# Reworking the last inverse standard deviations: batch 14 moved to GpSimd, batch 15 and the tail chunk refined on VectorE from a ScalarE square root

A Trainium2 kernel in raw Bass, reviewed for correctness before it was run.

## The reference

~~~python
import numpy as np
import jax
import jax.numpy as jnp
def _softmax(x, axis=-1):
    return jax.nn.softmax(x, axis=axis)
def _gelu(x):
    return jax.nn.gelu(x, approximate=True)
def _silu(x):
    return jax.nn.silu(x)
def _sigmoid(x):
    return jax.nn.sigmoid(x)
def _layernorm(x, axis=-1, eps=1e-05):
    m = jnp.mean(x, axis=axis, keepdims=True)
    v = jnp.var(x, axis=axis, keepdims=True)
    return (x - m) / jnp.sqrt(v + eps)
def _scatter_add(tgt, idx, src, axis=0):
    return tgt.at[idx].add(src)
def _segment_sum(src, seg, n):
    return jax.ops.segment_sum(src, seg, n)
kernel_name = 'mk_adj_resnorm_d2_adj_r2_f76ee5'
def setup_inputs(seed: int=0):
    np.random.seed(seed)
    _w = jnp.asarray
    def _rec_inputs():
        import jax
        import jax.numpy as jnp
        _gk = jax.random.key(seed)
        x = 7.22e-05 + 1 * jax.random.normal(jax.random.fold_in(_gk, 1), (16, 512, 128), jnp.float32)
        _w = (1.0 + jnp.arange(512, dtype=jnp.float32)) ** (-0.5)
        _w = _w / _w.mean()
        _pij = jnp.clip(0.015625 * _w[:, None] * _w[None, :], 0.0, 1.0)
        _a = jax.random.uniform(jax.random.fold_in(_gk, 2), (16, 512, 512)) < _pij
        _af = _a.astype(jnp.float32)
        adj = _af
        _nm = jnp.ones((16, 512), dtype=bool)
        nodemask = jnp.where(_nm, 1.0, 0.0).astype(jnp.float32)
        return (x, adj, nodemask)
    x, adj, nodemask = _rec_inputs()
    def _L0_gnn_setup():
        import jax, jax.numpy as jnp
        import numpy as np
        B, N, D, C, L = (64, 256, 128, 128, 5)
        EDGE_P = 0.02
        def _gru_cell(m, h, w_ih, w_hh, b_ih, b_hh):
            gi = m @ w_ih.T + b_ih
            gh = h @ w_hh.T + b_hh
            i_r, i_z, i_n = jnp.split(gi, 3, axis=-1)
            h_r, h_z, h_n = jnp.split(gh, 3, axis=-1)
            r = jax.nn.sigmoid(i_r + h_r)
            z = jax.nn.sigmoid(i_z + h_z)
            n = jnp.tanh(i_n + r * h_n)
            return (1.0 - z) * n + z * h
        key = jax.random.key(seed)
        ks = jax.random.split(key, 8)
        x = jax.random.normal(ks[0], (B, N, D), dtype=jnp.float32)
        adj = (jax.random.uniform(ks[1], (B, N, N)) < EDGE_P).astype(jnp.float32)
        mask = jnp.ones((B, N), dtype=jnp.float32)
        s = 1.0 / np.sqrt(C).astype(np.float32)
        weight = jax.random.uniform(ks[2], (L, C, C), minval=-s, maxval=s, dtype=jnp.float32)
        w_ih = jax.random.uniform(ks[3], (3 * C, C), minval=-s, maxval=s, dtype=jnp.float32)
        w_hh = jax.random.uniform(ks[4], (3 * C, C), minval=-s, maxval=s, dtype=jnp.float32)
        b_ih = jax.random.uniform(ks[5], (3 * C,), minval=-s, maxval=s, dtype=jnp.float32)
        b_hh = jax.random.uniform(ks[6], (3 * C,), minval=-s, maxval=s, dtype=jnp.float32)
        return dict(x=x, adj=adj, mask=mask, weight=weight, w_ih=w_ih, w_hh=w_hh, b_ih=b_ih, b_hh=b_hh)
    _L0_gnn_all = _L0_gnn_setup()
    _L0_gnn_in = {k: v for k, v in _L0_gnn_all.items() if k in ('weight', 'w_ih', 'w_hh', 'b_ih', 'b_hh')}
    del _L0_gnn_all
    def _L1_gnn_setup():
        import jax, jax.numpy as jnp
        import numpy as np
        GROUPS = [list(range(25)), [0, 1, 2, 3, 4, 5, 6, 7, 8], [0, 9, 10, 11, 12, 13, 14], [6, 7, 8, 12, 13, 14], [3, 4, 5, 9, 10, 11]]
        B, N, D_IN, D_HID = (4096, 25, 128, 256)
        def _graph_conv(x, adj, W, b):
            n = adj.shape[-1]
            A = adj + jnp.eye(n, dtype=adj.dtype)
            deg = jnp.sum(A, axis=-1)
            deg_safe = jnp.where(deg == 0, 1.0, deg)
            dinv = jnp.where(deg == 0, 0.0, deg_safe ** (-0.5))
            norm_adj = dinv[:, :, None] * A * dinv[:, None, :]
            support = jnp.einsum('bnd,de->bne', x, W)
            out = jnp.einsum('bnm,bme->bne', norm_adj, support) + b
            return jax.nn.relu(out)
        key = jax.random.key(seed)
        ks = jax.random.split(key, 7)
        s1 = float(np.sqrt(6.0 / (D_IN + D_HID)))
        s2 = float(np.sqrt(6.0 / (D_HID + D_IN)))
        return {'x': jax.random.normal(ks[0], (B, N, D_IN), dtype=jnp.float32), 'adj': jax.random.uniform(ks[1], (B, N, N), dtype=jnp.float32), 'W1': jax.random.uniform(ks[2], (5, D_IN, D_HID), jnp.float32, -s1, s1), 'b1': jnp.zeros((5, D_HID), dtype=jnp.float32), 'W2': jax.random.uniform(ks[3], (5, D_HID, D_IN), jnp.float32, -s2, s2), 'b2': jnp.zeros((5, D_IN), dtype=jnp.float32), 'fusion_w': jnp.ones((5,), dtype=jnp.float32)}
    _L1_gnn_all = _L1_gnn_setup()
    _L1_gnn_in = {k: v for k, v in _L1_gnn_all.items() if k in ('W1', 'b1', 'W2', 'b2', 'fusion_w')}
    del _L1_gnn_all
    return {'x': x, 'adj': adj, 'nodemask': nodemask, 'L0_gnn_weight': _L0_gnn_in['weight'], 'L0_gnn_w_ih': _L0_gnn_in['w_ih'], 'L0_gnn_w_hh': _L0_gnn_in['w_hh'], 'L0_gnn_b_ih': _L0_gnn_in['b_ih'], 'L0_gnn_b_hh': _L0_gnn_in['b_hh'], 'L1_gnn_W1': _L1_gnn_in['W1'], 'L1_gnn_b1': _L1_gnn_in['b1'], 'L1_gnn_W2': _L1_gnn_in['W2'], 'L1_gnn_b2': _L1_gnn_in['b2'], 'L1_gnn_fusion_w': _L1_gnn_in['fusion_w']}
def reference(x, adj, nodemask, L0_gnn_weight, L0_gnn_w_ih, L0_gnn_w_hh, L0_gnn_b_ih, L0_gnn_b_hh, L1_gnn_W1, L1_gnn_b1, L1_gnn_W2, L1_gnn_b2, L1_gnn_fusion_w):
    import jax
    import jax.numpy as jnp
    def _L0_gnn_ref(x, adj, mask, weight, w_ih, w_hh, b_ih, b_hh):
        import jax, jax.numpy as jnp
        import numpy as np
        B, N, D, C, L = (64, 256, 128, 128, 5)
        EDGE_P = 0.02
        def _gru_cell(m, h, w_ih, w_hh, b_ih, b_hh):
            gi = m @ w_ih.T + b_ih
            gh = h @ w_hh.T + b_hh
            i_r, i_z, i_n = jnp.split(gi, 3, axis=-1)
            h_r, h_z, h_n = jnp.split(gh, 3, axis=-1)
            r = jax.nn.sigmoid(i_r + h_r)
            z = jax.nn.sigmoid(i_z + h_z)
            n = jnp.tanh(i_n + r * h_n)
            return (1.0 - z) * n + z * h
        A = (adj != 0).astype(x.dtype)
        h = x
        for l in range(weight.shape[0]):
            m = jnp.einsum('bnd,de->bne', h, weight[l])
            agg = jnp.einsum('bij,bid->bjd', A, m)
            h = _gru_cell(agg, h, w_ih, w_hh, b_ih, b_hh)
        return h * mask[..., None]
    def _L1_gnn_ref(x, adj, W1, b1, W2, b2, fusion_w):
        import jax, jax.numpy as jnp
        import numpy as np
        GROUPS = [list(range(25)), [0, 1, 2, 3, 4, 5, 6, 7, 8], [0, 9, 10, 11, 12, 13, 14], [6, 7, 8, 12, 13, 14], [3, 4, 5, 9, 10, 11]]
        B, N, D_IN, D_HID = (4096, 25, 128, 256)
        def _graph_conv(x, adj, W, b):
            n = adj.shape[-1]
            A = adj + jnp.eye(n, dtype=adj.dtype)
            deg = jnp.sum(A, axis=-1)
            deg_safe = jnp.where(deg == 0, 1.0, deg)
            dinv = jnp.where(deg == 0, 0.0, deg_safe ** (-0.5))
            norm_adj = dinv[:, :, None] * A * dinv[:, None, :]
            support = jnp.einsum('bnd,de->bne', x, W)
            out = jnp.einsum('bnm,bme->bne', norm_adj, support) + b
            return jax.nn.relu(out)
        norm_w = jax.nn.softmax(fusion_w)
        fused = jnp.zeros_like(x)
        for g, idx_list in enumerate(GROUPS):
            idx = jnp.asarray(idx_list)
            x_g = x[:, idx, :]
            adj_g = adj[:, idx][:, :, idx]
            h = _graph_conv(x_g, adj_g, W1[g], b1[g])
            out_g = _graph_conv(h, adj_g, W2[g], b2[g])
            fused = fused.at[:, idx, :].add(norm_w[g] * out_g)
        return fused
    x = _layernorm(x + _L0_gnn_ref(x, adj, nodemask, L0_gnn_weight, L0_gnn_w_ih, L0_gnn_w_hh, L0_gnn_b_ih, L0_gnn_b_hh), axis=-1)
    x = _layernorm(x + _L1_gnn_ref(x, adj, L1_gnn_W1, L1_gnn_b1, L1_gnn_W2, L1_gnn_b2, L1_gnn_fusion_w), axis=-1)
    return x
_drawn_inputs = setup_inputs
def setup_inputs(seed=0):
    import zlib
    import numpy as np
    out = dict(_drawn_inputs(seed))
    spreads = {'L1_gnn_b1': (0.0, 0.8), 'L1_gnn_b2': (0.0, 2.0), 'L1_gnn_fusion_w': (1.0, 0.6)}
    factors = {'L1_gnn_W1': 3.957, 'L1_gnn_W2': 3.175}
    for name, (base, spread) in spreads.items():
        noise = np.random.default_rng([zlib.crc32(name.encode()), seed]).standard_normal(out[name].shape)
        drawn = base * np.exp(spread * noise) if base else spread * noise
        out[name] = jnp.asarray(drawn.astype(out[name].dtype))
    for name, factor in factors.items():
        out[name] = (out[name] * factor).astype(out[name].dtype)
    return out
~~~

## The kernel before

This version passed the check below.

Parts that the change does not touch are left out, as marked.

~~~python
from contextlib import ExitStack
from math import e as EULER
import concourse.bass as bass
from concourse import mybir
ALU = mybir.AluOpType
ACT = mybir.ActivationFunctionType
AX_X = mybir.AxisListType.X
F32 = mybir.dt.float32
F16 = mybir.dt.float16
F8 = mybir.dt.float8e4
U32 = mybir.dt.uint32
P = 128
B, N, D = 16, 512, 128
L = 5
NI = N // P
K = B * L
GROUPS = [list(range(25)), [0, 1, 2, 3, 4, 5, 6, 7, 8], [0, 9, 10, 11, 12, 13, 14],
          [6, 7, 8, 12, 13, 14], [3, 4, 5, 9, 10, 11]]
G = len(GROUPS)
HID = 256
NH = HID // P
Q = 4
S = P // Q
NC = B // Q
EPS = 1e-5
WARM_UP = 6
WSCALE = 1024.0
UNSCALE = 1.0 / WSCALE
ROUNDS = [(0, 1, 2, 3),
# ... lines 30 to 43 left out
GRAPH = [g for turn in ROUNDS for g in turn]
LAYER = [GRAPH[:t].count(g) for t, g in enumerate(GRAPH)]
STEP_OF = {(g, l): t for t, (g, l) in enumerate(zip(GRAPH, LAYER))}
FIRST = [STEP_OF[b, 0] for b in range(B)]
FINAL = [STEP_OF[b, L - 1] for b in range(B)]
PREV = [STEP_OF[g, l - 1] if l else None for g, l in zip(GRAPH, LAYER)]
BY_DMA = E0 = 12
SPLIT = [l < L - 1 or g < BY_DMA for g, l in zip(GRAPH, LAYER)]
KEPT = [sum(SPLIT[:t + 1]) for t in range(K)]
TURNED = [3 if b < BY_DMA else 1 for b in range(B)]
SCALED = [t + (3 if b < BY_DMA else 2) for b, t in enumerate(TURNED)]
NEW_LAYER = [LAYER.index(l) for l in range(L)]
assert len(GRAPH) == K and FIRST == sorted(FIRST) and FINAL == sorted(FINAL)
assert all(t - p >= 4 for t, p in enumerate(PREV) if p is not None)
CAST_AT = {4: 5, 5: 6, 6: 11, 7: 15, 8: 19, 9: 23, 10: 27, 11: 36, 12: 46, 13: 49, 14: 51, 15: 53}
LOAD_A_AT = {4: 3, 5: 4, 6: 8, 7: 12, 8: 16, 9: 20, 10: 24, 11: 31, 12: 39, 13: 43, 14: 47, 15: 50}
LOAD_X_AT = {4: 2, 5: 3, 6: 9, 7: 15, 8: 25, 9: 28, 10: 34, 11: 37, 12: 44, 13: 46, 14: 48, 15: 51}
# ... lines 61 to 63 left out
TAIL = NC - 1
SLOT = [Q * sum(len(m) for m in GROUPS[1:g]) for g in range(1, G + 1)]
PACK = SLOT[-1]
WIDE = P + PACK
BATCH_AT = {"prep": (62, 0), "A01": (64, 0), "A2": (71, 1), "B0": (72, 0), "B1": (72, 1), "S": (73, 0),
            "T": (73, 1), "D": (74, 0), "sum": (75, 0)}
BATCH_MM = {n: i + 1 for i, n in enumerate(("selt", "bdd", "A01", "A2", "B0a", "B0b", "B1a", "B1b", "Sa", "Sb",
                                            "Ta", "Tb", "Da", "Db", "sum"))}
BATCH_EA = {n: i + 1 for i, n in enumerate(("selt", "A01", "A2", "B0a", "B0b", "B1a", "B1b", "Sa", "Sb",
                                            "Ta", "Tb", "Db"))}
BATCH_GP = {n: i + 1 for i, n in enumerate(("zero", "sel", "ge", "le", "br", "bda", "row"))}
EARLY = K - 2
assert E0 == Q * TAIL
COLS_OF = [slice(S if t >= K - Q else 0, N) for t in range(K)]
ROWS_OF = [S if max(m) >= S // 2 else S // 2 for m in GROUPS]
BIAS_ROW = len(GROUPS[0])
assert BIAS_ROW < S
LAST_BIAS_ROW = P - S + BIAS_ROW
assert ROWS_OF == [S] + [S // 2] * (G - 1)
COL = [sum(Q * r for r in ROWS_OF[:g]) for g in range(G + 1)]
def batch_stage(k, half):
    for name, at in BATCH_AT.items():
        if at == (k, half):
# ... lines 87 to 96 left out
def graph_net_kernel(nc, x, adj, nodemask, weight, w_ih, w_hh, b_ih, b_hh, W1, b1, W2, b2, fusion_w, out):
    ctx = ExitStack()
    with ctx:
        def sb(name, shape, dt):
            return ctx.enter_context(nc.sbuf_tensor(name, shape, dt))
        def pb(name, shape):
            return ctx.enter_context(nc.psum_tensor(name, shape, F32))
        def sem(name):
            return ctx.enter_context(nc.semaphore(name))
        A8 = sb("A8", [P, B, NI, N], F8)
        HT = sb("HT", [P, B, 2, N], F16)
        H = sb("H", [P, B, N], F32)
        AS = sb("AS", [P, 3, NI, N], F32)
        XS = sb("XS", [P, 3, NI, D], F32)
        XR = sb("XR", [P, 3, NI, D], F32)
        NAT = sb("NAT", [P, 2, 2, NI, D], F16)
        AG = sb("AG", [P, 2, 2, N], F16)
        Y = sb("Y", [P, 4, NI, D], F32)
        YM = sb("YM", [P, NI, D], F32)
        R = sb("R", [P, N], F32)
        Z = sb("Z", [P, N], F32)
        T = sb("T", [P, N], F32)
        ZH = sb("ZH", [P, N], F32)
        WC = sb("WC", [P, L, 2, 3, D], F16)
        WH = sb("WH", [P, 2, 3, D], F16)
        BRZ = sb("BRZ", [P, 2], F32)
        BHN = sb("BHN", [P, 1], F32)
        IDF = sb("IDF", [P, P], F32)
        I32 = sb("I32", [P, S], F32)
        rows_m, rows_i, rows_h, rows_1 = 0, B * NI, B * NI + 3, B * NI + 6
        ROWS = sb("ROWS", [rows_1 + G * NH, P], F32)
        COLS = sb("COLS", [P, rows_1 + G * NH], F32)
        MASK = COLS[:, 0:rows_i].rearrange("p (b i) -> p b i", b=B)
        BI = COLS[:, rows_i:rows_h]
        BH = COLS[:, rows_h:rows_1]
        B1 = COLS[:, rows_1:].rearrange("p (g j) -> p g j", g=G)
        ST = sb("ST", [P, NI, 6], F32)
        ZST = sb("ZST", [P, 6], F32)
        ZSTB = sb("ZSTB", [P, TAIL, 6], F32)
        MV = sb("MV", [P, 4 + NC, NI, 2], F32)
        VE = sb("VE", [P, 4 + NC, NI + 1], F32)
        RS = sb("RS", [P, 4 + NC, NI + 1], F32)
        NB = sb("NB", [P, 4, NI + 1], F32)
        NHALF = sb("NHALF", [P, G * NC], F32)
        ONE = sb("ONE", [P, 2], F32)
        EPSC = sb("EPSC", [P, 2], F32)
        SD = sb("SD", [P, 2, NI + 1], F32)
        BD = sb("BD", [P, G, NC, Q, S], F32)
        X1 = sb("X1", [P, NC, D], F32)
        CM = sb("CM", [P, G, S], F32)
        CMT = sb("CMT", [P, G, S], F32)
        FW = sb("FW", [P, G], F32)
        FX = sb("FX", [P, G], F32)
        EC = sb("EC", [P, G], F32)
        FS = sb("FS", [P, 4], F32)
        MS = sb("MS", [P, G], F32)
        DEG = sb("DEG", [P, 3, G * NC], F32)
        DG = [DEG[:, i, :] for i in range(3)]
        W1S = sb("W1S", [P, G, HID], F32)
        W2S = sb("W2S", [P, G, NH, D], F32)
        BDT = sb("BDT", [P, G, Q, S], F32)
        YT = sb("YT", [P, COL[G]], F32)
        H1 = sb("H1", [P, NH, G, P], F32)
        S2 = sb("S2", [P, G, D], F32)
        ZO = sb("ZO", [P, D], F32)
        scr = BD[:, :, :, :, :].rearrange("p g c q s -> p (g c q s)")
        WI = scr[:, 0:3 * D].rearrange("p (g e) -> p g e", g=3)
        WHS = scr[:, 3 * D:6 * D].rearrange("p (g e) -> p g e", g=3)
        WL = scr[:, 6 * D:11 * D].rearrange("p (l e) -> p l e", l=L)
        WT = scr[:, 11 * D:15 * D]
        WIT = WT[:, 0:3 * D]
        WLT = scr[:, 14 * D:19 * D].rearrange("p (l e) -> p l e", l=L)
        y_flat = Y[:, :, :, :].rearrange("p s i d -> p (s i d)")
        y_end = G * NC * S
        AM = y_flat[:, 0:y_end].rearrange("p (g c m) -> p g c m", g=G, c=NC)
        AT = y_flat[:, y_end:2 * y_end].rearrange("p (g c m) -> p g c m", g=G, c=NC)
        AB = y_flat[:, 2 * y_end:2 * y_end + NC * S].rearrange("p (c m) -> p c m", c=NC)
        AMF = y_flat[:, 0:y_end].rearrange("p (x m) -> p x m", m=S)
# ... lines 175 to 185 left out
        XE = as_flat[:, 0:D]
        RE = as_flat[:, D:2 * D]
        ZE = as_flat[:, 2 * D:3 * D]
        TE = as_flat[:, 3 * D:4 * D]
        ZHE = as_flat[:, 4 * D:5 * D]
        HE = as_flat[:, 5 * D:6 * D]
        YE = pA2[:, 0, 0:P]
        AGE = as_flat[:, 7 * D:8 * D].bitcast(F16).rearrange("p (h q n) -> p h q n", h=2, q=Q)
        HP = as_flat[:, 8 * D:9 * D].rearrange("p (q n) -> p q n", q=Q)
        ME = ONE[:, 1:2]
        def as_part(at, n):
            return as_flat[:, 9 * D + at:9 * D + at + n]
        YTB = as_part(0, TAIL * WIDE).rearrange("p (c x) -> p c x", c=TAIL)
        H1B = as_part(720, NH * TAIL * WIDE).rearrange("p (h c x) -> p h c x", h=NH, c=TAIL)
        STB = as_part(2160, TAIL * 2 * P).rearrange("p (c x) -> p c x", c=TAIL)
        S2B = as_part(2928, TAIL * 2 * D).rearrange("p (c j e) -> p c j e", c=TAIL, j=2)
        FUB = as_part(3696, TAIL * D).rearrange("p (c e) -> p c e", c=TAIL)
        BDD = as_part(4080, TAIL * P).rearrange("p (c x) -> p c x", c=TAIL)
        SELT = as_part(4464, P)
        BDA = as_part(2928, TAIL * WIDE).rearrange("p (c x) -> p c x", c=TAIL)
        SEL = as_part(720, P)
        GM = as_part(848, PACK)
        BR = as_part(976, PACK)
        RDB = as_part(0, TAIL * D)
# ... lines 210 to 213 left out
        LAST_BANKS = [pA2[:, 1, :], pC, pA2[:, 0, :], pC, pA2[:, 1, :], pR, pZ]
        LAST_PARTS = [slice(0, 3), slice(3, G)]
        FUT = pF[:, 0:D]
        BACK_BANKS = [pF] * (B - 1) + [pHN]
        AGC = pC[:, 0:S]
# ... lines 219 to 255 left out
        BD_STEPS = 4 + Q
# ... lines 257 to 288 left out
        f_var = sem("f_var")
        f_rs = sem("f_rs")
        f_sd = sem("f_sd")
        f_nb = sem("f_nb")
        f_sc = sem("f_sc")
        f_x1 = sem("f_x1")
        f_on = sem("f_on")
        f_dn = sem("f_dn")
        f_dv = sem("f_dv")
        c_mm = sem("c_mm")
        c_ea = sem("c_ea")
        g_mm = sem("g_mm")
        g_ea = sem("g_ea")
        g_gp = sem("g_gp")
        g_dv = sem("g_dv")
        g_fu = sem("g_fu")
        g_z = sem("g_z")
        g_rs = sem("g_rs")
        g_zo = sem("g_zo")
        z_v = sem("z_v")
        z_p = sem("z_p")
        z_o = sem("z_o")
        ld_e = sem("ld_e")
        e_ag = sem("e_ag")
        e_ac = sem("e_ac")
        e_hi = sem("e_hi")
        e_lo = sem("e_lo")
        e_mm = sem("e_mm")
        e_r = sem("e_r")
        e_z = sem("e_z")
        e_zh = sem("e_zh")
        e_t = sem("e_t")
        e_n = sem("e_n")
# ... lines 322 to 329 left out
        def _(sp):
# ... lines 331 to 360 left out
            def store_y(b):
# ... lines 362 to 367 left out
                if b != B - 2:
                    sp.wait_ge(f_on, b + 1 if b < B - 2 else b)
                if b < B - 1:
                    sp.dma_start(out[b, S:P, :], Y[S:P, b % 4, 0, :]).then_inc(st_y[b % 4], 16)
# ... lines 372 to 404 left out
                sp.wait_ge(st_y[slot], 32 * (B // 4))
            sp.wait_ge(st_z, 16 * NC)
        @block.gpsimd
        def _(pool):
            g_ = nc.gpsimd
            g_.memset(IDF[:, :], 0.0).then_inc(ident, 1)
            pool.wait_ge(ident, 1)
            g_.affine_select(out=IDF[:, :], in_=IDF[:, :], compare_op=ALU.not_equal, fill=1.0,
                             base=0, pattern=[[-1, P]], channel_multiplier=1).then_inc(ident, 1)
            g_.memset(ONE[:, :], 1.0).then_inc(consts, 1)
            g_.memset(EC[:, :], EULER)
            g_.memset(NHALF[:, :], -0.5)
            g_.memset(EPSC[:, 0:1], EPS * EPS)
            g_.memset(EPSC[:, 1:2], EPS)
            g_.memset(CM[:, :, :], 0.0).then_inc(masks0, 1)
            pool.wait_ge(masks0, 1)
            for g, members in enumerate(GROUPS):
                for run in runs_of(members):
                    last = g_.memset(CM[:, g, run[0]:run[-1] + 1], 1.0)
            last.then_inc(masks0, 1)
            def natural_lo(t):
                b = GRAPH[t]
                pool.wait_ge(nat_hi, b + 1)
                g_.tensor_tensor(NAT[:, t % 2, 1, :, :], XS[:, b % 3, :, :], NAT[:, t % 2, 0, :, :],
                                 ALU.subtract).then_inc(nat_lo, 1)
            def first_state(t):
                b = GRAPH[t]
                if t < 2:
                    pool.wait_ge(x_hi, t + 1)
                    pool.wait_ge(x_lo, t + 1)
                else:
                    pool.wait_ge(turn[t % 2], 16 * (t // 2))
                g_.tensor_tensor(H[:, b, :], HT[:, b, 0, :], HT[:, b, 1, :], ALU.add).then_inc(hm, 1)
            def kept_share(k):
                b = GRAPH[k]
# ... lines 440 to 446 left out
            def halves(b):
                if b > 0:
                    pool.wait_ge(f_y, b)
                pool.wait_ge(back_t[b % 2], 16 * (b // 2 + 1))
                g_.tensor_tensor(YM[:, :, :], y_halves(b)[:, 0], y_halves(b)[:, 1], ALU.add).then_inc(f_sum, 1)
            def state_lo(k):
                b = GRAPH[k]
                pool.wait_ge(h_hi, KEPT[k])
                g_.tensor_tensor(HT[:, b, 1, :], H[:, b, :], HT[:, b, 0, :], ALU.subtract).then_inc(h_lo, 1)
            def residual(b):
# ... lines 457 to 459 left out
                pool.wait_ge(ld_xr[b % 3], 16 * (b // 3 + 1))
                g_.tensor_tensor(Y[:, b % 4, :, :], YM[:, :, :], XR[:, b % 3, :, :], ALU.add).then_inc(f_y, 1)
            def inverse_root(b):
                w = b % 4
                if b >= 4:
                    pool.wait_ge(f_on, b - 3)
                if b < E0:
                    pool.wait_ge(f_mv, b + 1)
                    g_.tensor_scalar(VE[:, w, 0:NI], MV[:, w, :, 1], 1.0 + EPS, EPS * EPS, ALU.mult, ALU.add)
                    g_.tensor_scalar(VE[:, w, NI:NI + 1], MV[:, w, 0:1, 1], EPS, None, ALU.add).then_inc(f_sc, 1)
                    pool.wait_ge(f_sc, 3 * b + 1)
                    g_.tensor_tensor(RS[:, w, :], VE[:, w, :], NHALF[:, 0:NI + 1], ALU.pow).then_inc(f_sc, 1)
                    pool.wait_ge(f_sc, 3 * b + 2)
                    g_.tensor_tensor(VE[:, w, 0:NI], MV[:, w, :, 0], RS[:, w, 0:NI], ALU.mult)
                    g_.tensor_tensor(VE[:, w, NI:NI + 1], MV[:, w, 0:1, 0], RS[:, w, NI:NI + 1], ALU.mult).then_inc(f_sc, 1)
                    pool.wait_ge(f_sc, 3 * b + 3)
                    g_.tensor_scalar(NB[:, w, :], VE[:, w, :], -1.0, None, ALU.mult).then_inc(f_nb, 1)
                    return
                pool.wait_ge(f_var, b - E0 + 1)
                g_.tensor_tensor(RS[:, w, 0:NI], VE[:, w, 0:NI], NHALF[:, 0:NI], ALU.pow).then_inc(f_rs, 1)
            def inverse_roots_batch():
                pool.wait_ge(g_z, 3)
                g_.tensor_tensor(RS[:, 4:4 + TAIL, 0], VE[:, 4:4 + TAIL, 0], NHALF[:, 0:TAIL], ALU.pow).then_inc(g_rs, 1)
            def prepare_batch(k):
                at = [sum(len(m) for m in GROUPS[1:g]) for g in range(1, G + 1)]
# ... lines 485 to 503 left out
                elif 59 <= k < 61:
# ... lines 505 to 510 left out
                    if g == G - 1:
                        last.then_inc(g_gp, 1)
                        pool.wait_ge(g_gp, BATCH_GP["bda"])
                        rows = BD[:, 0, 0:TAIL, :, 0:len(GROUPS[0])].rearrange("p c q n -> p (c q) n")
                        g_.tensor_scalar(rows, rows, IDF[:, BIAS_ROW:BIAS_ROW + 1], None, ALU.add).then_inc(g_gp, 1)
                elif k == 57:
                    for g in range(1, G):
# ... lines 518 to 543 left out
            def early_root():
                pool.wait_ge(e_var, 3)
                g_.tensor_tensor(RS[:, 4 + TAIL, 1:2], VE[:, 4 + TAIL, 1:2], NHALF[:, 0:1], ALU.pow).then_inc(e_rs, 1)
            def normalise(b, blocks):
                w = b % 4
# ... lines 549 to 552 left out
            links = [0]
            def link(ins):
                links[0] += 1
                ins.then_inc(bd_p, 1)
# ... lines 557 to 610 left out
            for k in range(2, K):
# ... lines 612 to 635 left out
                    first_state(k + 2)
                for b in range(B):
                    if k == FINAL[b] + TURNED[b] and b < B - 2:
                        residual(b)
                    if k == FINAL[b] + SCALED[b] - 1 and b < E0:
                        inverse_root(b)
                prepare(k)
                prepare_batch(k)
            assert links[0] == BD_STEPS - 1
            residual(B - 2)
            pool.wait_ge(f_nb, E0 + 2)
            normalise(E0, range(2))
            normalise(E0 + 1, range(2))
            pool.wait_ge(f_rs, 3)
            normalise(B - 2, range(2))
        @block.tensor
        def _(pe):
            mm = nc.tensor.matmul
            tr = nc.tensor.transpose
            pe.wait_ge(ident, 2)
            for _ in range(WARM_UP):
                mm(pHN[:, 0:P], IDF[:, :], IDF[:, :], start=True, stop=True)
            def transpose_x(t, bank):
                pe.wait_ge(ld_x[t], 16)
                for i in range(NI):
# ... lines 661 to 774 left out
            def conv_a(c, bank):
# ... lines 776 to 778 left out
                mm(bank[:, COL[1]:COL[G]].rearrange("p (g q n) -> p g q n", g=G - 1, q=Q), X1[:, c, :],
                   BD[:, 1:G, c, :, 0:S // 2], start=True, stop=True).then_inc(c_mm, 1)
            def conv_b(part, bank):
                groups = LAST_PARTS[part]
                n = COL[groups.stop] - COL[groups.start]
# ... lines 784 to 809 left out
            def batch(stage):
# ... lines 811 to 827 left out
                elif stage in ("B0", "B1"):
                    h = int(stage[1])
                    pe.wait_ge(g_ea, BATCH_EA["B0a" if h else "A2"])
                    mm(wide[0], W1S[:, 0, h * P:(h + 1) * P], YTB[:, :, 0:P], start=True, stop=True).then_inc(g_mm, 1)
                    if h == 0:
# ... lines 833 to 951 left out
        def _(act):
# ... lines 953 to 997 left out
            def merged_hi(l, bank):
                act.wait_ge(wc_mm, l + 1)
                fn(WC[:, l, 0, :, :].rearrange("p g d -> p (g d)"), bank[:, 0:3 * D], ACT.Copy,
                   scale=WSCALE).then_inc(wc_hi, 1)
            def aggregated_hi(k):
                act.wait_ge(ag_mm, k + 1)
# ... lines 1004 to 1009 left out
            def reset_gate(k):
# ... lines 1011 to 1013 left out
                cs = COLS_OF[k]
                fn(R[:, cs], pR[:, cs], ACT.Sigmoid, bias=BRZ[:, 0:1], scale=UNSCALE).then_inc(sig_r, 1)
            def update_gate(k):
                act.wait_ge(z_mm, k + 1)
# ... lines 1018 to 1020 left out
                cs = COLS_OF[k]
                fn(Z[:, cs], pZ[:, cs], ACT.Sigmoid, bias=BRZ[:, 1:2], scale=UNSCALE).then_inc(sig_z, 1)
            def new_gate(k):
                act.wait_ge(u_v, k + 1)
                cs = COLS_OF[k]
                fn(pIN[:, cs], T[:, cs], ACT.Tanh, bias=BI[:, 2:3], scale=UNSCALE).then_inc(n_a, 1)
            def masked(b):
                act.wait_ge(f_mm, b - BY_DMA + 1)
# ... lines 1029 to 1032 left out
            def early_hi():
                act.wait_ge(e_ac, 1)
                fn(AGE[:, 0, Q - 1, :], AGC, ACT.Copy).then_inc(e_hi, 1)
            def early_gate(out, bank, bias, done):
                act.wait_ge(e_mm, 1)
                fn(out, bank, ACT.Sigmoid, bias=bias, scale=UNSCALE).then_inc(done, 1)
            def early_new():
                act.wait_ge(e_t, 2)
                fn(pINE, TE, ACT.Tanh, bias=BI[:, 2:3], scale=UNSCALE).then_inc(e_n, 1)
            def normalise(b, blocks=range(NI)):
                w = b % 4
                act.wait_ge(f_nb, b + 1 if b < B - 2 else b)
                if b < E0:
                    n = b % Q
                    fn(X1[S * n:S * n + S, b // Q, :], Y[0:S, w, 0, :], ACT.Identity,
                       bias=NB[0:S, w, NI:NI + 1], scale=RS[0:S, w, NI:NI + 1]).then_inc(f_x1, 1)
                    blocks = list(blocks)[1:] + [0]
                for i in blocks:
                    if b < E0 and i == 0:
                        act.wait_ge(f_x1, b + 1)
                    last = fn(Y[:, w, i, :], Y[:, w, i, :], ACT.Identity,
                              bias=NB[:, w, i:i + 1], scale=RS[:, w, i:i + 1])
                last.then_inc(f_on, 1)
            def read_a(c, bank):
                act.wait_ge(c_mm, 1)
                fn(YT[:, :], bank[:, 0:COL[G]], ACT.Copy).then_inc(c_ea, 1)
            def read_b(part, bank):
                act.wait_ge(c_mm, 2 + part)
                act.wait_ge(zero_p, 1)
                groups = LAST_PARTS[part]
                n = COL[groups.stop] - COL[groups.start]
                for g in range(groups.start, groups.stop):
                    for h in range(NH):
                        at = h * n + COL[g] - COL[groups.start]
                        last = fn(H1[:, h, g, :].rearrange("p (q n) -> p q n", n=S)[:, :, 0:ROWS_OF[g]],
                                  bank[:, at:at + COL[g + 1] - COL[g]].rearrange("p (q n) -> p q n", q=Q), ACT.Relu,
                                  bias=B1[:, g, h:h + 1])
                last.then_inc(c_ea, 1)
            def deviation(b):
                act.wait_ge(f_mv, b + 1)
                fn(SD[:, b % 2, 0:NI], MV[:, b % 4, :, 1], ACT.Sqrt, bias=EPSC[:, 0:1], scale=1.0 + EPS).then_inc(f_sd, 1)
            def deviation_z():
                act.wait_ge(z_v, 2)
                fn(SD[:, 0, NI:NI + 1], MV[:, 4 + TAIL, 0:1, 1], ACT.Sqrt, bias=EPSC[:, 1:2], scale=1.0).then_inc(z_p, 1)
            wide = [t[:, 0:TAIL * P].rearrange("p (c x) -> p c x", c=TAIL) for t in (pC, pF)]
            short = pF[:, 0:TAIL * PACK].rearrange("p (c x) -> p c x", c=TAIL)
            def batch(stage):
                if stage == "prep":
                    act.wait_ge(g_mm, BATCH_MM["selt"])
                    fn(SELT, pC[:, 0:P], ACT.Copy).then_inc(g_ea, 1)
                elif stage == "A01":
                    act.wait_ge(g_mm, BATCH_MM["A01"])
                    fn(YTB[:, 0:2, :].rearrange("p c x -> p (c x)"), pC[:, 0:2 * WIDE], ACT.Copy).then_inc(g_ea, 1)
                elif stage == "A2":
                    act.wait_ge(g_mm, BATCH_MM["A2"])
                    fn(YTB[:, 2, :], pC[:, 0:WIDE], ACT.Copy).then_inc(g_ea, 1)
                elif stage in ("B0", "B1"):
                    h = int(stage[1])
                    act.wait_ge(g_mm, BATCH_MM[stage + "a"])
                    act.wait_ge(g_dv, 1)
                    fn(H1B[:, h, :, 0:P], wide[0], ACT.Relu, bias=B1[:, 0, h:h + 1]).then_inc(g_ea, 1)
                    act.wait_ge(g_mm, BATCH_MM[stage + "b"])
                    for g in range(1, G):
# ... lines 1096 to 1113 left out
            for row, src in ((rows_i, b_ih.rearrange("(g p) -> g p", p=P)),
                             (rows_h, b_hh.rearrange("(g p) -> g p", p=P)),
                             (rows_m, nodemask.rearrange("b (i p) -> (b i) p", p=P)),
                             (rows_1, b1.rearrange("g (j p) -> (g j) p", p=P))):
                act.dma_start(ROWS[row:row + src.shape[0], :], src).then_inc(ld_r, 16)
            act.wait_ge(consts, 1)
            fn(FS[:, 3:4], ONE[:, 0:1], ACT.Sigmoid)
# ... lines 1121 to 1123 left out
            fn(WH[:, 0, :, :].rearrange("p g d -> p (g d)"), pA2[:, 1, 0:3 * D], ACT.Copy,
               scale=WSCALE).then_inc(wh_hi, 1)
            act.wait_ge(wi_t, 1)
            fn(WT, pIN[:, :], ACT.Copy).then_inc(wi_v, 1)
# ... lines 1128 to 1182 left out
            read_b(1, LAST_BANKS[2])
            fn(FS[:, 3:4], ONE[:, 0:1], ACT.Sqrt)
            def read_s(part):
                act.wait_ge(c_mm, 4 + part)
                groups = LAST_PARTS[part]
                n = (groups.stop - groups.start) * D
                fn(S2[0:LAST_BIAS_ROW, groups, :].rearrange("p g e -> p (g e)"),
                   LAST_BANKS[3 + part][0:LAST_BIAS_ROW, 0:n], ACT.Copy).then_inc(c_ea, 1)
            def read_d(part):
                act.wait_ge(c_mm, 6 + part)
                groups = LAST_PARTS[part]
                n = (groups.stop - groups.start) * D
                fn(H1[:, 0, groups, :].rearrange("p g e -> p (g e)"), LAST_BANKS[5 + part][:, 0:n],
                   ACT.Relu).then_inc(c_ea, 1)
            act.wait_ge(b2_v, 1)
            read_s(0)
            normalise(E0 + 1, range(2, NI))
            deviation(B - 2)
            read_s(1)
            read_d(0)
            read_d(1)
            deviation(B - 1)
            normalise(B - 1, range(2, NI))
            deviation_z()
            act.wait_ge(z_o, 1)
            act.dma_start(out[E0:B, 0:S, :], ZO[:, :]).then_inc(st_z, 16)
        @block.vector
        def _(dve):
            v = nc.vector
            links = [0]
            def link(ins):
                links[0] += 1
                ins.then_inc(chain, 1)
                dve.wait_ge(chain, links[0])
            def transposed_lo(t, bank):
                dve.wait_ge(x_hi, t + 1)
                v.tensor_tensor(HT[:, t, 1, :], bank[:, :], HT[:, t, 0, :], ALU.subtract).then_inc(x_lo, 1)
            def split_lo(dst_hi, dst_lo, bank):
                return v.scalar_tensor_tensor(out=dst_lo, in0=bank[:, 0:3 * D].rearrange("p (g d) -> p g d", g=3),
                                              scalar=WSCALE, in1=dst_hi, op0=ALU.mult, op1=ALU.subtract)
            def merged_lo(l, bank):
# ... lines 1224 to 1238 left out
            def candidate(k):
                cs = COLS_OF[k]
                dve.wait_ge(sig_r, k + 1)
                v.scalar_tensor_tensor(out=T[:, cs], in0=pHN[:, cs], scalar=BHN[:, 0:1], in1=R[:, cs],
                                       op0=ALU.add, op1=ALU.mult).then_inc(t_v, 1)
                dve.wait_ge(t_v, k + 1)
                dve.wait_ge(in_mm, k + 1)
                v.tensor_tensor(T[:, cs], pIN[:, cs], T[:, cs], ALU.add).then_inc(u_v, 1)
            def new_state(k):
                cs = COLS_OF[k]
# ... lines 1249 to 1257 left out
            def early_candidate():
                dve.wait_ge(e_r, 1)
                dve.wait_ge(e_mm, 2)
                v.scalar_tensor_tensor(out=TE, in0=pHNE, scalar=BHN[:, 0:1], in1=RE,
                                       op0=ALU.add, op1=ALU.mult).then_inc(e_t, 1)
                dve.wait_ge(e_t, 1)
                v.tensor_tensor(TE, pINE, TE, ALU.add).then_inc(e_t, 1)
            def early_state():
                dve.wait_ge(e_n, 1)
# ... lines 1267 to 1271 left out
            def early_stats():
                dve.wait_ge(e_tr, 1)
                dve.wait_ge(ld_e, 16)
                v.scalar_tensor_tensor(out=YE, in0=pA2[:, 0, 0:P], scalar=ME, in1=XE,
                                       op0=ALU.mult, op1=ALU.add).then_inc(e_y, 1)
                dve.wait_ge(e_y, 1)
                v.bn_stats(ZST[:, :], YE).then_inc(e_var, 1)
                dve.wait_ge(e_var, 1)
                v.bn_aggr(MV[:, 4 + TAIL, 1, :], ZST[:, :]).then_inc(e_var, 1)
                dve.wait_ge(e_var, 2)
                v.tensor_scalar(VE[:, 4 + TAIL, 1:2], MV[:, 4 + TAIL, 1:2, 1], EPS, None, ALU.add).then_inc(e_var, 1)
            def early_x():
                dve.wait_ge(e_rs, 1)
                v.tensor_scalar(X1[:, TAIL, :], YE, MV[:, 4 + TAIL, 1, 0:1], RS[:, 4 + TAIL, 1:2],
                                ALU.subtract, ALU.mult).then_inc(e_x, 1)
            def masked(b):
                if b < BY_DMA:
                    dve.wait_ge(f_sum, b + 1)
                    src = YM[:, :, :]
                else:
                    dve.wait_ge(f_mm, b - BY_DMA + 1)
                    dve.wait_ge(f_y, b)
# ... lines 1294 to 1296 left out
                dve.wait_ge(f_y, b + 1)
                for i in range(NI):
                    last = v.bn_stats(ST[:, i, :], Y[:, b % 4, i, :])
                last.then_inc(f_st, 1)
            def variances(b):
                w = b % 4
                dve.wait_ge(f_st, b + 1)
                if b >= 4:
                    dve.wait_ge(f_nb, b - 3)
                for i in range(NI):
                    last = v.bn_aggr(MV[:, w, i, :], ST[:, i, :])
                last.then_inc(f_mv, 1)
                if E0 <= b < B - 2:
                    dve.wait_ge(f_mv, b + 1)
                    v.tensor_scalar(VE[:, w, 0:NI], MV[:, w, :, 1], 1.0 + EPS, EPS * EPS, ALU.mult, ALU.add)\
                        .then_inc(f_var, 1)
            def stats(b):
                if b > 0:
                    dve.wait_ge(f_mv, b)
                stats_of_rows(b)
                variances(b)
            def scales(b):
                w = b % 4
                dve.wait_ge(f_rs, b - E0 + 1)
                v.scalar_tensor_tensor(out=NB[:, w, 0:NI], in0=MV[:, w, :, 0], scalar=-1.0, in1=RS[:, w, 0:NI],
                                       op0=ALU.mult, op1=ALU.mult).then_inc(f_nb, 1)
            def inverse(b):
                dve.wait_ge(f_sd, b - B + 3)
                dve.wait_ge(f_on, b - 3)
                v.reciprocal(RS[:, b % 4, 0:NI], SD[:, b % 2, 0:NI]).then_inc(f_rs, 1)
            def normalise(b, blocks):
                w = b % 4
                dve.wait_ge(f_rs, b - E0 + 1)
                for i in blocks:
                    last = v.tensor_scalar(Y[:, w, i, :], Y[:, w, i, :], MV[:, w, i, 0:1], RS[:, w, i:i + 1],
                                           ALU.subtract, ALU.mult)
                last.then_inc(f_dv, 1)
            def masked_residual(b):
                dve.wait_ge(f_mm, b - BY_DMA + 1)
                dve.wait_ge(st_y[b % 4], 32 * (b // 4))
                dve.wait_ge(ld_xr[b % 3], 16 * (b // 3 + 1))
                for i in range(NI):
                    last = v.scalar_tensor_tensor(out=Y[:, b % 4, i, :], in0=BACK_BANKS[b][:, i * P:(i + 1) * P],
                                                  scalar=MASK[:, b, i:i + 1], in1=XR[:, b % 3, i, :],
                                                  op0=ALU.mult, op1=ALU.add)
                last.then_inc(f_y, 1)
            def softmax_shift():
                dve.wait_ge(ld_f, 16)
                link(v.tensor_reduce(FS[:, 1:2], FW[:, :], AX_X, ALU.max))
                v.tensor_scalar(FX[:, :], FW[:, :], FS[:, 1:2], None, ALU.subtract).then_inc(fw_x, 1)
            def softmax_scale():
# ... lines 1348 to 1405 left out
            def batch_matrices():
# ... lines 1407 to 1412 left out
                link(v.tensor_tensor(STB[:, :, WIDE:WIDE + G - 1],
                                     pC[:, None, P + 1:P + G].to_broadcast([P, TAIL, G - 1]),
                                     FW[:, None, 1:G].to_broadcast([P, TAIL, G - 1]), ALU.mult))
                v.tensor_tensor(blocks, blocks, BR[:, None, :].to_broadcast([P, TAIL, PACK]), ALU.add).then_inc(g_dv, 1)
            def batch_first():
                dve.wait_ge(g_mm, BATCH_MM["Da"])
                v.scalar_tensor_tensor(out=FUB[:, :, :], in0=wide[0], scalar=0.0, in1=X1[:, 0:TAIL, :],
                                       op0=ALU.max, op1=ALU.add).then_inc(g_fu, 1)
            def batch_sum():
                dve.wait_ge(g_mm, BATCH_MM["sum"])
                dve.wait_ge(g_fu, 1)
                v.tensor_tensor(FUB[:, :, :], wide[1], FUB[:, :, :], ALU.add).then_inc(g_fu, 1)
                dve.wait_ge(g_fu, 2)
                for c in range(TAIL):
# ... lines 1427 to 1429 left out
                for c in range(TAIL):
                    last = v.bn_aggr(MV[:, 4 + c, 0, :], ZSTB[:, c, :])
                last.then_inc(g_z, 1)
                dve.wait_ge(g_z, 2)
                v.tensor_scalar(VE[:, 4:4 + TAIL, 0], MV[:, 4:4 + TAIL, 0, 1], EPS, None, ALU.add).then_inc(g_z, 1)
            def batch_normalise():
                dve.wait_ge(g_rs, 1)
                for c in range(TAIL):
                    last = v.tensor_scalar(FUB[:, c, :], FUB[:, c, :], MV[:, 4 + c, 0, 0:1], RS[:, 4 + c, 0:1],
                                           ALU.subtract, ALU.mult)
                last.then_inc(g_zo, 1)
            def stats_z():
                dve.wait_ge(c_mm, 8)
                v.bn_stats(ZST[:, :], FUT).then_inc(z_v, 1)
                dve.wait_ge(z_v, 1)
                v.bn_aggr(MV[:, 4 + TAIL, 0, :], ZST[:, :]).then_inc(z_v, 1)
            def normalise_z():
                dve.wait_ge(z_p, 1)
                v.reciprocal(RS[:, 4 + TAIL, 0:1], SD[:, 0, NI:NI + 1]).then_inc(z_v, 1)
                dve.wait_ge(z_v, 3)
                v.tensor_scalar(ZO[:, :], FUT, MV[:, 4 + TAIL, 0, 0:1], RS[:, 4 + TAIL, 0:1],
                                ALU.subtract, ALU.mult).then_inc(z_o, 1)
            transposed_lo(0, pF)
            dve.wait_ge(wh_hi, 1)
            split_lo(WH[:, 0, :, :], WH[:, 1, :, :], pA2[:, 1, :]).then_inc(wh_lo, 1)
            cast_first(0)
            cast_first(1)
            cast_first(2)
            cast_first(3)
            merged_lo(0, pIN)
            dve.wait_ge(cols_t, 1)
            link(v.tensor_copy(COLS[:, :], pC[:, 0:COLS.shape[1]]))
            v.tensor_tensor(BRZ[:, :], BI[:, 0:2], BH[:, 0:2], ALU.add)
            v.tensor_scalar(BHN[:, :], BH[:, 2:3], WSCALE, None, ALU.mult).then_inc(cols_v, 1)
            aggregated_lo(0)
# ... lines 1465 to 1469 left out
            for k in range(1, K):
# ... lines 1471 to 1483 left out
                if k == EARLY:
                    early_stats()
                    dve.wait_ge(f_mv, E0)
                    stats_of_rows(E0)
                    early_x()
# ... lines 1489 to 1510 left out
                for b in range(B):
                    if k == FINAL[b] + TURNED[b] and b < E0:
                        masked(b)
                    if k == FINAL[b] + TURNED[b] + 1 and b < E0:
                        if b < BY_DMA:
                            stats_of_rows(b)
                        else:
                            stats(b)
                if k == EARLY - 1:
                    early_candidate()
                if k == EARLY:
                    variances(E0)
                prepare(k)
            masked(B - 2)
            scales(E0 + 1)
            new_state(K - 1)
            stats(B - 2)
            masked_residual(B - 1)
            dve.wait_ge(f_mv, B - 1)
            stats_of_rows(B - 1)
            inverse(B - 2)
            variances(B - 1)
            inverse(B - 1)
            scales(B - 1)
            normalise(B - 1, range(2))
            stats_z()
            normalise(B - 2, range(2, NI))
            normalise_z()
_INS = ['x', 'adj', 'nodemask', 'L0_gnn_weight', 'L0_gnn_w_ih', 'L0_gnn_w_hh', 'L0_gnn_b_ih', 'L0_gnn_b_hh',
        'L1_gnn_W1', 'L1_gnn_b1', 'L1_gnn_W2', 'L1_gnn_b2', 'L1_gnn_fusion_w']
def kernel(**inputs):
    import numpy as _np
    import concourse.bacc as _bacc
    from concourse.bass_utils import run_bass_kernel_spmd as _run
    nc = _bacc.Bacc("TRN2", target_bir_lowering=False, num_devices=1)
    arrays, args = {}, []
    for name in _INS:
        a = _np.ascontiguousarray(inputs[name])
        arrays[f"in_{name}_dram"] = a
        args.append(nc.dram_tensor(f"in_{name}_dram", a.shape, mybir.dt.from_np(a.dtype), kind="ExternalInput").ap())
    args.append(nc.dram_tensor("out_dram", (B, N, D), F32, kind="ExternalOutput").ap())
# ... lines 1552 to 1555 left out
~~~

## The change

The last three layernorm scales no longer rest on ScalarE's approximate square root alone. Batch 14 takes the GpSimd `pow` path that batches 12 and 13 already use. For batch 15 and the tail chunk, ScalarE produces half the deviation, and VectorE combines it with a quarter of the variance in one Heron step before the reciprocal. This shortens ScalarE's tail by one root and removes the `z_p` semaphore.

~~~diff
--- before.py
+++ after.py
@@ -139,9 +139,9 @@
         NB = sb("NB", [P, 4, NI + 1], F32)
         NHALF = sb("NHALF", [P, G * NC], F32)
         ONE = sb("ONE", [P, 2], F32)
         EPSC = sb("EPSC", [P, 2], F32)
-        SD = sb("SD", [P, 2, NI + 1], F32)
+        SD = sb("SD", [P, NI + 1], F32)
         BD = sb("BD", [P, G, NC, Q, S], F32)
         X1 = sb("X1", [P, NC, D], F32)
         CM = sb("CM", [P, G, S], F32)
         CMT = sb("CMT", [P, G, S], F32)
@@ -305,9 +305,8 @@
         g_z = sem("g_z")
         g_rs = sem("g_rs")
         g_zo = sem("g_zo")
         z_v = sem("z_v")
-        z_p = sem("z_p")
         z_o = sem("z_o")
         ld_e = sem("ld_e")
         e_ag = sem("e_ag")
         e_ac = sem("e_ac")
@@ -413,10 +412,10 @@
                              base=0, pattern=[[-1, P]], channel_multiplier=1).then_inc(ident, 1)
             g_.memset(ONE[:, :], 1.0).then_inc(consts, 1)
             g_.memset(EC[:, :], EULER)
             g_.memset(NHALF[:, :], -0.5)
-            g_.memset(EPSC[:, 0:1], EPS * EPS)
-            g_.memset(EPSC[:, 1:2], EPS)
+            g_.memset(EPSC[:, 0:1], EPS * EPS / 4)
+            g_.memset(EPSC[:, 1:2], EPS / 4)
             g_.memset(CM[:, :, :], 0.0).then_inc(masks0, 1)
             pool.wait_ge(masks0, 1)
             for g, members in enumerate(GROUPS):
                 for run in runs_of(members):
@@ -644,8 +643,9 @@
             assert links[0] == BD_STEPS - 1
             residual(B - 2)
             pool.wait_ge(f_nb, E0 + 2)
             normalise(E0, range(2))
+            inverse_root(B - 2)
             normalise(E0 + 1, range(2))
             pool.wait_ge(f_rs, 3)
             normalise(B - 2, range(2))
         @block.tensor
@@ -1067,14 +1067,14 @@
                         last = fn(H1[:, h, g, :].rearrange("p (q n) -> p q n", n=S)[:, :, 0:ROWS_OF[g]],
                                   bank[:, at:at + COL[g + 1] - COL[g]].rearrange("p (q n) -> p q n", q=Q), ACT.Relu,
                                   bias=B1[:, g, h:h + 1])
                 last.then_inc(c_ea, 1)
-            def deviation(b):
-                act.wait_ge(f_mv, b + 1)
-                fn(SD[:, b % 2, 0:NI], MV[:, b % 4, :, 1], ACT.Sqrt, bias=EPSC[:, 0:1], scale=1.0 + EPS).then_inc(f_sd, 1)
-            def deviation_z():
+            def root():
+                act.wait_ge(f_mv, B)
+                fn(SD[:, 0:NI], MV[:, (B - 1) % 4, :, 1], ACT.Sqrt, bias=EPSC[:, 0:1], scale=(1.0 + EPS) / 4).then_inc(f_sd, 1)
+            def root_z():
                 act.wait_ge(z_v, 2)
-                fn(SD[:, 0, NI:NI + 1], MV[:, 4 + TAIL, 0:1, 1], ACT.Sqrt, bias=EPSC[:, 1:2], scale=1.0).then_inc(z_p, 1)
+                fn(SD[:, NI:NI + 1], MV[:, 4 + TAIL, 0:1, 1], ACT.Sqrt, bias=EPSC[:, 1:2], scale=0.25).then_inc(f_sd, 1)
             wide = [t[:, 0:TAIL * P].rearrange("p (c x) -> p c x", c=TAIL) for t in (pC, pF)]
             short = pF[:, 0:TAIL * PACK].rearrange("p (c x) -> p c x", c=TAIL)
             def batch(stage):
                 if stage == "prep":
@@ -1196,15 +1196,14 @@
                    ACT.Relu).then_inc(c_ea, 1)
             act.wait_ge(b2_v, 1)
             read_s(0)
             normalise(E0 + 1, range(2, NI))
-            deviation(B - 2)
             read_s(1)
             read_d(0)
             read_d(1)
-            deviation(B - 1)
+            root()
             normalise(B - 1, range(2, NI))
-            deviation_z()
+            root_z()
             act.wait_ge(z_o, 1)
             act.dma_start(out[E0:B, 0:S, :], ZO[:, :]).then_inc(st_z, 16)
         @block.vector
         def _(dve):
@@ -1305,12 +1304,13 @@
                     dve.wait_ge(f_nb, b - 3)
                 for i in range(NI):
                     last = v.bn_aggr(MV[:, w, i, :], ST[:, i, :])
                 last.then_inc(f_mv, 1)
-                if E0 <= b < B - 2:
+                if b >= E0:
+                    part = 1 if b < B - 1 else 4
                     dve.wait_ge(f_mv, b + 1)
-                    v.tensor_scalar(VE[:, w, 0:NI], MV[:, w, :, 1], 1.0 + EPS, EPS * EPS, ALU.mult, ALU.add)\
-                        .then_inc(f_var, 1)
+                    v.tensor_scalar(VE[:, w, 0:NI], MV[:, w, :, 1], (1.0 + EPS) / part, EPS * EPS / part,
+                                    ALU.mult, ALU.add).then_inc(f_var, 1)
             def stats(b):
                 if b > 0:
                     dve.wait_ge(f_mv, b)
                 stats_of_rows(b)
@@ -1319,12 +1319,20 @@
                 w = b % 4
                 dve.wait_ge(f_rs, b - E0 + 1)
                 v.scalar_tensor_tensor(out=NB[:, w, 0:NI], in0=MV[:, w, :, 0], scalar=-1.0, in1=RS[:, w, 0:NI],
                                        op0=ALU.mult, op1=ALU.mult).then_inc(f_nb, 1)
-            def inverse(b):
-                dve.wait_ge(f_sd, b - B + 3)
-                dve.wait_ge(f_on, b - 3)
-                v.reciprocal(RS[:, b % 4, 0:NI], SD[:, b % 2, 0:NI]).then_inc(f_rs, 1)
+            def inverse(out, half, quarter):
+                for i in range(out.shape[1]):
+                    h = half[:, i:i + 1]
+                    last = v.tensor_scalar(out[:, i:i + 1], quarter[:, i:i + 1], h, h, ALU.mult, ALU.add)
+                link(last)
+                return v.reciprocal(out, out)
+            def inverse_root():
+                w = (B - 1) % 4
+                dve.wait_ge(f_var, Q)
+                dve.wait_ge(f_sd, 1)
+                dve.wait_ge(f_on, B - Q)
+                inverse(RS[:, w, 0:NI], SD[:, 0:NI], VE[:, w, 0:NI]).then_inc(f_rs, 1)
             def normalise(b, blocks):
                 w = b % 4
                 dve.wait_ge(f_rs, b - E0 + 1)
                 for i in blocks:
@@ -1442,12 +1450,15 @@
                 dve.wait_ge(c_mm, 8)
                 v.bn_stats(ZST[:, :], FUT).then_inc(z_v, 1)
                 dve.wait_ge(z_v, 1)
                 v.bn_aggr(MV[:, 4 + TAIL, 0, :], ZST[:, :]).then_inc(z_v, 1)
+                dve.wait_ge(z_v, 2)
+                v.tensor_scalar(VE[:, 4 + TAIL, 0:1], MV[:, 4 + TAIL, 0:1, 1], 0.25, EPS / 4, ALU.mult, ALU.add)\
+                    .then_inc(z_v, 1)
             def normalise_z():
-                dve.wait_ge(z_p, 1)
-                v.reciprocal(RS[:, 4 + TAIL, 0:1], SD[:, 0, NI:NI + 1]).then_inc(z_v, 1)
                 dve.wait_ge(z_v, 3)
+                dve.wait_ge(f_sd, 2)
+                link(inverse(RS[:, 4 + TAIL, 0:1], SD[:, NI:NI + 1], VE[:, 4 + TAIL, 0:1]))
                 v.tensor_scalar(ZO[:, :], FUT, MV[:, 4 + TAIL, 0, 0:1], RS[:, 4 + TAIL, 0:1],
                                 ALU.subtract, ALU.mult).then_inc(z_o, 1)
             transposed_lo(0, pF)
             dve.wait_ge(wh_hi, 1)
@@ -1527,11 +1538,10 @@
             stats(B - 2)
             masked_residual(B - 1)
             dve.wait_ge(f_mv, B - 1)
             stats_of_rows(B - 1)
-            inverse(B - 2)
             variances(B - 1)
-            inverse(B - 1)
+            inverse_root()
             scales(B - 1)
             normalise(B - 1, range(2))
             stats_z()
             normalise(B - 2, range(2, NI))
~~~

## The check

The check is the build for the chip, then a run in the instruction-level simulator with its race detector on. The run must end, and the outputs must be finite and agree with the reference within bounds. The ways it can end:

A. it passes
B. a data race: two accesses to the same memory (SBUF, PSUM or DRAM) that nothing orders, a PSUM bank conflict among them
C. a semaphore race: a wait that different increments can meet, or an increment or clear that is not ordered with a wait and can change what the wait sees
D. deadlock or hang: instructions wait on each other for ever, whether the build finds the cycle, the simulator stops, or the run times out
E. NaN or inf turns up in an output or on the way
F. wrong values: finite, but they differ from the reference by more than the check allows
G. a read of memory that was never written or still holds another tile's data, or an access out of bounds
H. the build refuses the kernel: no space, an operand or instruction that the hardware rules do not allow, or a check of the builder such as low-precision accumulation
I. the chip stops the program with an error

## The review, before the run

**Numerics of `inverse` (highest risk).** Let V = (1+EPS)·var + EPS², and s = √V.
- `root()` uses scale `(1.0 + EPS) / 4` and bias `EPS * EPS / 4`, so `half` is h = s/2.
- `variances(15)` uses `part = 4`, so `quarter` is q = V/4 = s²/4.
- Heron's step from these operands is q/h + h = s/2 + s/2 = s, whose reciprocal is the wanted scale.
- The code writes `v.tensor_scalar(out[:, i:i + 1], quarter[:, i:i + 1], h, h, ALU.mult, ALU.add)`. That is q·h + h = (s/2)(1 + s²/4), which equals s only when V = 4.

The rows are x (variance about 1) plus a bounded GRU state, so V should be well under 4. For V = 1.4, s = 1.183, h = 0.592 and q = 0.35. The code gets 0.799, so RS is 1.25 where 0.845 is right, about 48% too large.

The wrong RS reaches these places:
- It reaches `scales(B - 1)`, ScalarE's `normalise(B - 1, range(2, NI))` and VectorE's `normalise(B - 1, range(2))`, which cover `out[15, 32:]`.
- `root_z` and `normalise_z` use the same helper with 0.25 and `EPS / 4`, so the `ZO` rows `out[12:16, 0:32]` are also mis-scaled unless their variance happens to be 4.
- The values stay finite. No later instruction compensates.

**`f_rs` (second risk).** Increments 1 and 2 come from GpSimd for batches 12 and 13.
- Increment 3 moves from VectorE to GpSimd's `inverse_root(B - 2)`, while 4 stays on VectorE.
- VectorE's `inverse_root` waits on `f_var` 4, `f_sd` 1 and `f_on` 12. None of these follows GpSimd's third increment.
- GpSimd's `pool.wait_ge(f_rs, 3)` could therefore be met by 1, 2 and VectorE's increment while its own `pow` is still in flight.
- By time, the `pow` should land well before, since VectorE still has batch 15's residual, statistics and a ScalarE round trip to do.
- A strict happens-before detector could still call this a semaphore race. It is the main alternative outcome. `scales(B - 1)` needs all four increments and is safe.

**`f_var`.** It now counts batches 12 to 15 as 1 to 4, all from VectorE. GpSimd waits for 14-12+1 = 3 and VectorE for `Q` = 4. These match.

**`f_sd`.** Only ScalarE increments it: `root` gives 1 and `root_z` gives 2. The VectorE waits are 1 and 2.

**`z_v`.** bn_stats gives 1, bn_aggr 2 and the quarter variance 3, all on VectorE. `root_z` waits for 2 and `normalise_z` for 3.

**RS and VE reuse.**
- RS slot 2 is rewritten after `f_on` 11, once ScalarE finished batch 10. Slot 3 is rewritten after `f_on` 12, which covers batch 11.
- `variances` waits `f_nb` 11 and 12 before rewriting VE slots 2 and 3, so GpSimd's earlier use is over.
- Tail slot 7 uses column 0; `early_stats` used column 1.

**Same-engine read after write.** The Trainium skill's page "VectorE: DVE Perf Modes" says drain alone does not make this safe. `link(last)` puts a `chain` wait before `v.reciprocal(out, out)`. `normalise_z` links the reciprocal before using RS. `scales(B - 1)` and `normalise(B - 1)` wait on `f_rs` 4.

**Shapes.** SD is [P, 5], with 0:4 and 4:5 written once each. The operands are [P, 1] fp32 columns and both pointer scalars share a dtype. No read precedes its write.

**Deadlock.** GpSimd's new wait on `f_var` 3 depends on VectorE's `stats(B - 2)`, which needs GpSimd's earlier `residual(B - 2)`. There is no cycle.

**`EPSC`.** It is rescaled consistently for both of its visible readers.

Least trust: the operator pair in `inverse`.

Chances: A 2%, B 4%, C 27%, D 1%, E 1%, F 63%, G 1%, H 1%, I 0%.

Forecast: F.

## The result

The version failed with a semaphore race.

~~~text
SemaphoreRace: DVE (I-6964) increments semaphore 184:f_rs from 3 to 4 and is not ordered after Pool (I-1231)'s wait for it >= 3, which can be met by Pool (I-1227) (incremented it to 3) and also by this update: on hardware the wait may pass after either.
~~~

## The repair

A later version passed the same check. Against the failing version:

~~~diff
--- before.py
+++ after.py
@@ -284,18 +284,19 @@
         f_mm = sem("f_mm")
         f_ym = sem("f_ym")
         f_y = sem("f_y")
         f_st = sem("f_st")
         f_mv = sem("f_mv")
         f_var = sem("f_var")
         f_rs = sem("f_rs")
         f_sd = sem("f_sd")
         f_nb = sem("f_nb")
+        f_inv = sem("f_inv")
         f_sc = sem("f_sc")
         f_x1 = sem("f_x1")
         f_on = sem("f_on")
         f_dn = sem("f_dn")
         f_dv = sem("f_dv")
         c_mm = sem("c_mm")
         c_ea = sem("c_ea")
         g_mm = sem("g_mm")
         g_ea = sem("g_ea")
@@ -1309,38 +1310,44 @@
                     part = 1 if b < B - 1 else 4
                     dve.wait_ge(f_mv, b + 1)
                     v.tensor_scalar(VE[:, w, 0:NI], MV[:, w, :, 1], (1.0 + EPS) / part, EPS * EPS / part,
                                     ALU.mult, ALU.add).then_inc(f_var, 1)
             def stats(b):
                 if b > 0:
                     dve.wait_ge(f_mv, b)
                 stats_of_rows(b)
                 variances(b)
+            def root_of(b):
+                if b < B - 1:
+                    dve.wait_ge(f_rs, b - E0 + 1)
+                else:
+                    dve.wait_ge(f_inv, 1)
             def scales(b):
                 w = b % 4
-                dve.wait_ge(f_rs, b - E0 + 1)
+                root_of(b)
                 v.scalar_tensor_tensor(out=NB[:, w, 0:NI], in0=MV[:, w, :, 0], scalar=-1.0, in1=RS[:, w, 0:NI],
                                        op0=ALU.mult, op1=ALU.mult).then_inc(f_nb, 1)
             def inverse(out, half, quarter):
+                link(v.reciprocal(out, half))
                 for i in range(out.shape[1]):
-                    h = half[:, i:i + 1]
-                    last = v.tensor_scalar(out[:, i:i + 1], quarter[:, i:i + 1], h, h, ALU.mult, ALU.add)
+                    last = v.tensor_scalar(out[:, i:i + 1], quarter[:, i:i + 1], out[:, i:i + 1], half[:, i:i + 1],
+                                           ALU.mult, ALU.add)
                 link(last)
                 return v.reciprocal(out, out)
             def inverse_root():
                 w = (B - 1) % 4
                 dve.wait_ge(f_var, Q)
                 dve.wait_ge(f_sd, 1)
                 dve.wait_ge(f_on, B - Q)
-                inverse(RS[:, w, 0:NI], SD[:, 0:NI], VE[:, w, 0:NI]).then_inc(f_rs, 1)
+                inverse(RS[:, w, 0:NI], SD[:, 0:NI], VE[:, w, 0:NI]).then_inc(f_inv, 1)
             def normalise(b, blocks):
                 w = b % 4
-                dve.wait_ge(f_rs, b - E0 + 1)
+                root_of(b)
                 for i in blocks:
                     last = v.tensor_scalar(Y[:, w, i, :], Y[:, w, i, :], MV[:, w, i, 0:1], RS[:, w, i:i + 1],
                                            ALU.subtract, ALU.mult)
                 last.then_inc(f_dv, 1)
             def masked_residual(b):
                 dve.wait_ge(f_mm, b - BY_DMA + 1)
                 dve.wait_ge(st_y[b % 4], 32 * (b // 4))
                 dve.wait_ge(ld_xr[b % 3], 16 * (b // 3 + 1))
                 for i in range(NI):
~~~

## Which parts matter

Each of these was run through the same check:

- only the part of the repair at lines 293 to 293 (from `f_sc = sem("f_sc")`) of the failing version: failed with a semaphore race, as before
- only the part of the repair at lines 1324 to 1326 (from `for i in range(out.shape[1]):`) of the failing version: failed with a semaphore race, as before
- the repair without its part at lines 1324 to 1326 (from `for i in range(out.shape[1]):`) of the failing version: gave wrong values ("output 0 (16, 512, 128): relative error 1.456e-01 (under 2e-2 is asked for); farthest at (14, 27, 60): 6.610553741455078 for 4.131627082824707")
- the repair without its part at lines 1334 to 1337 (from `inverse(RS[:, w, 0:NI], SD[:, 0:NI], VE[:, w, 0:NI]).then_inc(f_rs, 1)`) of the failing version: failed with a semaphore race, as before

## Why

**The fault.** The change moved the step that finishes batch 14's inverse root, and with it an increment of `f_rs`, from VectorE (a reciprocal of ScalarE's square root) to GpSimd, but batch 15's step on VectorE went on counting on the same semaphore.

Before the change, `f_rs` received 1 and 2 from GpSimd (batches 12 and 13) and 3 and 4 from VectorE (`inverse(B - 2)`, then `inverse(B - 1)`). GpSimd's `pool.wait_ge(f_rs, 3)` could be met only by VectorE's first increment. VectorE had already waited for 2 in `scales(E0 + 1)`, and its second increment follows its first in program order.

After the change GpSimd makes three increments. The third is the `pow` in `inverse_root(B - 2)`, and VectorE makes one more at the end of its own `inverse_root`. Apart from `link`'s wait on VectorE's own `chain`, that VectorE function waits only for these:
- `dve.wait_ge(f_var, Q)`, which VectorE itself raises;
- `dve.wait_ge(f_sd, 1)`, raised by ScalarE after `f_mv` 16;
- `dve.wait_ge(f_on, B - Q)`, for ScalarE's earlier normalisations.

Nothing there follows GpSimd's third increment or its wait. The last `f_rs` value VectorE has seen is 2. Two combinations of increments can therefore raise the count to 3: GpSimd's 1 and 2 plus its own third, or the same 1 and 2 plus VectorE's increment while the `pow` is in flight.

The message says exactly this. Pool I-1227 raised the semaphore to 3, which by count is batch 14's `pow`. Pool I-1231 is the wait for 3. DVE I-6964 raised it from 3 to 4 and is not ordered after that wait. In the simulated run the third increment did come first; the detector objects because nothing forces that.

**What cures it.** The repair gives VectorE its own semaphore: `inverse(...).then_inc(f_inv, 1)`. `f_rs` then has three increments, all from GpSimd, so a wait for 3 can only mean that batch 14's root is done. This orders the events; it does not merely quiet the detector.

The run without the part that moves the increment (1334 to 1337) still raced, so that part is necessary. Declaring `f_inv` alone (293) changed nothing. `root_of` sends batch 15's readers to `f_inv`. Without it `scales(B - 1)` would wait for an `f_rs` value of 4 that is never reached (not run).

A wait for `f_rs` 3 on VectorE before its increment should also force the order (not run).

**A second, independent fault.** The Heron step is wrong. With h = s/2 and q = s²/4, the line `quarter[:, i:i + 1], h, h, ALU.mult, ALU.add` computes q·h + h, where q/h + h = s is wanted. The computed reciprocal is the wanted one times 2/(1 + s²/4), so it is too large while s² is below 4.

The repair first takes `v.reciprocal(out, half)`, then forms q·(1/h) + h. The run of the repair without this part gave wrong values, farthest at (14, 27, 60): 6.6106 for 4.1316, a ratio of 1.600.

Row 27 lies in the tail chunk that `normalise_z` scales, and no group index reaches 27. Its input is therefore an already normalised row, s² is about 1, and 2/1.25 = 1.6.

The arithmetic lines have nothing to do with the race: alone, they left it in place.

**Not settled.** The runs do not show how close in time the `pow` and VectorE's increment come. The body of GpSimd's `normalise` is left out.

## On a chip

The order is truly missing, so on a chip the wait could pass on VectorE's increment while batch 14's `pow` is unfinished, and `normalise(B - 2, range(2))` could then use stale scales; this rests on the code and the tool message. Harm needs the `pow` to lag behind VectorE's batch 15 statistics and a ScalarE round trip, and no run shows that. The Trainium skill's "GPSIMD Engine Reference" page reports stale reads where a different core wrote the partitions, while each core here would probably read its own, so actual damage is not shown; the wrong Heron step would give wrong numbers on a chip in any case.

## The review in hindsight

The review named the cause and chose another letter. Under `f_rs` it counted the four increments by engine, checked VectorE's waits on `f_var` 4, `f_sd` 1 and `f_on` 12, and stated that the wait for 3 could be met by VectorE's increment. That is the tool's message in substance.

The step that went wrong is "By time, the `pow` should land well before", followed by "could still call this a semaphore race" and 27% for C. Likely timing was taken as a reason to doubt the report. The check runs a race detector, and the review had already shown that no order exists. In the actual run the third increment did land first, and the detector objected all the same.

The order of failure was not weighed either. The race detector is on during the run, while wrong values appear only when the finished outputs are compared. With both faults present, the check reported the race.

The arithmetic finding was right. The run that kept the old Heron line gave wrong values, at a `ZO` row as the review said.

## What to carry to other kernels

When a producer moves to another engine, recount every semaphore it signals by engine. For each wait, ask whether an increment from a different engine can fill the count before the intended one; if no wait orders the two, order them, or give each engine its own semaphore and move every reader to the one it needs. Do not discount a missing order because the timing looks comfortable: here the detector reported it although the intended increment came first. When two faults are present, the one raised during the run can hide the one found in the outputs, so check an algebraic rewrite separately by putting in a known value such as s² = 1.
